# A change to a kernel

A Trainium2 kernel in raw Bass. Each change is traced through the code before it is run; then its result is given, and at the end why.

## The inputs

The reference program's inputs, by name, type and shape:

~~~text
x: float32 [3125, 256]
src: int32 [53125]
dst: int32 [53125]
L0_gnn_W: float32 [256, 256]
L0_gnn_att_src: float32 [4, 64]
L0_gnn_att_dst: float32 [4, 64]
L0_gnn_bias: float32 [256]
L0_ffn_router_w1: float32 [256, 128]
L0_ffn_router_b1: float32 [128]
L0_ffn_router_w2: float32 [128, 6]
L0_ffn_router_b2: float32 [6]
L0_ffn_expert_w1: float32 [6, 256, 256]
L0_ffn_expert_b1: float32 [6, 256]
L0_ffn_expert_w2: float32 [6, 256, 256]
L0_ffn_expert_b2: float32 [6, 256]
L0_ffn_expert_w3: float32 [6, 256, 256]
L0_ffn_expert_b3: float32 [6, 256]
~~~

## The kernel

This version passes the check below. Parts that the changes do not touch are left out, as marked.

~~~python
import concourse.bass as bass
from concourse import mybir
from collections import namedtuple
from contextlib import ExitStack
N, D, H, C = 3125, 256, 4, 64
NW, NP = 25, 125
E_IN = 53125
NT = 18
EC = 128 * NT
BLK = 8
NCOL = 416
NB_P = NCOL // BLK
# ... lines 13 to 15 left out
HC = C + 1
ROW = H * HC
K2 = D // 128
EX, RH = 6, 128
BIG = 1.0e30
EPS = 1e-5
SLOPE = 0.2
# ... lines 23 to 35 left out
NF = len(FFN)
N_FA = NF - 1
BEFORE_SPREAD, BEFORE_SUM, BEFORE_RUNS, BEFORE_MAXIMA = 2, 10, 17, NF - 2
PEX_AFTER, E2_AFTER = ("l1", 1), ("l2", 2)
Win = namedtuple("Win", "w q half")
# ... lines 41 to 44 left out
def gat_ffn(nc, x, src, dst, w_gnn, att_src, att_dst, gnn_bias, rw1, rb1, rw2, rb2,
            ew1, eb1, ew2, eb2, ew3, eb3, out):
    f32, bf16, i32, u32 = mybir.dt.float32, mybir.dt.bfloat16, mybir.dt.int32, mybir.dt.uint32
    ALU, ACT, AX = mybir.AluOpType, mybir.ActivationFunctionType, mybir.AxisListType
    ctx = ExitStack()
    with ctx:
        def sb(name, shape, dt=f32):
            return ctx.enter_context(nc.sbuf_tensor(name, shape, dt))
# ... lines 53 to 61 left out
        iota_n = sb("iota_n", [128, NP])
        wbase = sb("wbase", [128, NW + 1])
        pass_step = sb("pass_step", [1, NW])
        iota_e = sb("iota_e", [NP, 8])
# ... lines 66 to 79 left out
        X = work[0:NP, 0:NW * D].rearrange("p (t d) -> p t d", d=D)
        xw = sb("xw", [NP, 2, D])
        HS = sb("HS", [NP, NW, ROW + H])
# ... lines 83 to 88 left out
        MSG = work[:, NT * 128:NT * (128 + ROW)].rearrange("p (j r) -> p j r", r=ROW)
# ... lines 90 to 99 left out
        MAIN_T, EXTRA_T = pass_tiles("m"), pass_tiles("x")
        row_same = sb("row_same", [H, 256])
        row_pen = sb("row_pen", [H, 256])
        row_run = sb("row_run", [H, 256])
# ... lines 104 to 108 left out
        nval = sb("nval", [NP, 2, H])
# ... lines 110 to 112 left out
        lold = sb("lold", [NP, H])
        own = sb("own", [NP, H])
        fac = sb("fac", [NP, H])
        al = sb("al", [128, NT, H])
        lr = sb("lr", [128, NT, H])
        ev = sb("ev", [128, NT, H])
        st = sb("st", [NP, ROW])
        rden = sb("rden", [NP, H])
        gat = sb("gat", [NP, D])
        terms = sb("terms", [NP, EX + 3, D])
        xn = sb("xn", [NP, 2, D])
        stats = sb("stats", [NP, NW, 6])
        mean = sb("mean", [NP, NW])
        rs = sb("rs", [NP, NW])
        rv = sb("rv", [NP, NW])
        rt = sb("rt", [NP, NW])
        mv = sb("mv", [NP, 2])
        xT = sb("xT", [128, 2, K2, NP])
        rhid = sb("rhid", [RH, NP])
        h1 = sb("h1", [128, 2, K2, NP])
# ... lines 133 to 162 stand in the diff
        unsorted = sb("unsorted", [1, 1], i32)
        g_flat = G[0:NP, :, :, :].rearrange("p q j r -> p (q j r)")
        hs_flat = HS[:, :, :].rearrange("p w r -> p (w r)")
        keys_in = o_flat[0:NP, 0:SORT_KEYS].bitcast(i32)
        keys, key_no = hs_flat[:, 0:SORT_KEYS], hs_flat[:, SORT_KEYS:2 * SORT_KEYS]
        below = g_flat[:, NT * ROW:NT * ROW + SORT_KEYS]
        edge_no, rank, threshold, n_below, rank_i = (
            g_flat[:, 8 * ROW + i * SQ:8 * ROW + (i + 1) * SQ] for i in range(5))
        rank_i = rank_i.bitcast(i32)
        move_to = sb("move_to", [NP, 1], i32)
        move = sb("move", [NP, 2], i32)
# ... lines 174 to 206 left out
        s_chain = sem("s_chain")
        s_tick = sem("s_tick")
# ... lines 209 to 224 left out
        s_out = [sem("s_out0"), sem("s_out1")]
        s_x1 = sem("s_x1")
        s_piece = sem("s_piece")
        s_fa = sem("s_fa")
        s_fd = sem("s_fd")
        s_done = sem("s_done")
        s_lgm = sem("s_lgm")
        s_pex = sem("s_pex")
        s_gap = sem("s_gap")
        s_e2 = sem("s_e2")
        s_wts = sem("s_wts")
        Sems = namedtuple("Sems", "onehot ob turned ot cand row ends back mid mids nval spread old fac zed ev den "
                                  "msg agg merged")
        def pass_sems(s):
            return Sems(*[sem(f"s_{n}_{s}") for n in Sems._fields])
        MAIN_S, EXTRA_S = pass_sems("m"), pass_sems("x")
# ... lines 241 to 243 left out
        def row(t, w):
            return t[:, bass.ds(w, 1), :].rearrange("p a d -> p (a d)")
        def most_passes(eng):
            eng.wait_ge(s_plan, 1)
            return eng.value_load(plan[0:1, 2 * NW:2 * NW + 1], min_val=1, max_val=NW)
        def is_unsorted(eng):
            eng.wait_ge(s_order, 1)
            return eng.value_load(unsorted[0:1, 0:1], min_val=0, max_val=128)
        def extras(eng, most, x, w, body):
            with eng.If(most > 1):
                n = eng.value_load(plan[0:1, bass.ds(NW + w, 1)], min_val=1, max_val=NW)
                with eng.If(n > 1):
                    with eng.Fori(1, n) as c:
                        body(eng.snap(x), c)
                        eng.reg_add(x, x, 1)
        def windows(body):
            def run(eng):
                body(Win(0, 0, 0), False, True, True)
                with eng.Fori(0, (NW - 3) // 2) as i:
                    body(Win(i * 2 + 1, 1, i), True, True, True)
                    body(Win(i * 2 + 2, 0, i + 1), True, True, True)
                body(Win(NW - 2, 1, (NW - 2) // 2), True, True, False)
                body(Win(NW - 1, 0, (NW - 1) // 2), True, False, False)
            return run
        def val(eng, v):
            return v if isinstance(v, int) else eng.to_reg(v)
        def counter(eng, name):
            x = eng.alloc_register(name)
            eng.reg_mov(x, 0)
            return x
        @block.sync
        def _(sp):
# ... lines 276 to 278 left out
            def load_steps(steps):
                for c, d in steps:
                    for a, b in HALVES:
                        sp.dma_start(X[a:b, c:d, :], xv[a:b, c:d, :]).then_inc(s_x[c // X_STEP], 16)
# ... lines 283 to 287 left out
            sp.dma_start(edges[E_IN:E_PAD, :].rearrange("(p s) k -> p (s k)", p=3),
                         pads[:, :, :].rearrange("p s k -> p (s k)")).then_inc(s_edged, 16)
# ... lines 290 to 306 left out
            for c, d in STEPS:
                sp.wait_ge(s_hs, d)
                for a, b in HALVES:
                    sp.dma_start(tv[a:b, c:d, :], HS[a:b, c:d, 0:ROW]).then_inc(s_table, 16)
# ... lines 311 to 323 left out
            def window(v, prev, nxt, nxt2):
                if nxt2:
                    gathered, seen = val(sp, 16 * NT * (v.half + 1)), val(sp, v.w + 1)
                    e0 = first_edge(v.w + 2)
                    sp.wait_ge(s_gath[v.q], gathered)
                    sp.wait_ge(MAIN_S.onehot, seen)
                    load(e0, v.q)
                def extra(n, c):
                    e0 = first_edge(v.w)
                    start = nc.s_assert_within(e0 + c * (2 * EC), 0, 2 * BLK * NB, skip_runtime_bounds_check_because=
                                               "a pass starts before the window's last edge")
                    start, main, before = offset(start), val(sp, v.w + 1), val(sp, n + 1)
                    sp.wait_ge(MAIN_S.merged, main)
                    sp.wait_ge(EXTRA_S.merged, before)
                    sp.dma_start(XEI[:, :, :].rearrange("p j k -> p (j k)"),
                                 edge_list[bass.ds(start, 2 * EC)].rearrange("(p j) -> p j", p=128))\
                        .then_inc(s_xload, 16)
                extras(sp, most, x_no, v.w, extra)
                if nxt:
                    if prev:
                        used = val(sp, v.w)
                    at = offset((v.w + 1) * (NP * D))
                    if prev:
                        sp.wait_ge(s_x1, used)
                    load_x(at, 1 - v.q)
                if prev:
                    store(v.w - 1, 1 - v.q)
            def store(w, q):
                done, at = val(sp, w + 1), offset(w * (NP * D))
                sp.wait_ge(s_done, done)
                sp.dma_start(out_list[bass.ds(at, NP * D)].rearrange("(p d) -> p d", p=NP), yo[:, q, :]).then_inc(s_out[q], 16)
            def load_x(at, q):
                sp.dma_start(xw[:, q, :], x_list[bass.ds(at, NP * D)].rearrange("(p d) -> p d", p=NP)).then_inc(s_xw[q], 16)
            load(first_edge(0), 0)
            load(first_edge(1), 1)
            load_x(0, 0)
            windows(window)(sp)
            store(NW - 1, (NW - 1) % 2)
            sp.wait_ge(s_out[0], 16 * ((NW + 1) // 2))
            sp.wait_ge(s_out[1], 16 * (NW // 2))
            sp.wait_ge(s_table, 32 * len(STEPS))
        @block.gpsimd
        def _(pool):
            pool.memset(pads[:, :, 0:1], 0).then_inc(s_const, 1)
            pool.memset(pads[:, :, 1:2], PAD_DST).then_inc(s_const, 1)
# ... lines 369 to 376 left out
            def hold():
                pool.tensor_tensor(tick[:, :], tick[:, :], tick[:, :], ALU.mult).then_inc(s_tick, 1)
                pool.wait_ge(s_tick, 1)
                pool.sem_clear(s_tick)
# ... lines 381 to 388 left out
            with pool.If(is_unsorted(pool) > 0):
# ... lines 390 to 395 left out
                with pool.Fori(0, SQ) as s:
                    pool.tensor_copy(move_to[:, :], rank_i[:, bass.ds(s, 1)]).then_inc(s_tick, 1)
                    pool.tensor_copy(move[:, :], pairs_in[:, bass.ds(s, 1), :].rearrange("p a k -> p (a k)"))\
                        .then_inc(s_tick, 1)
                    pool.wait_ge(s_tick, 2)
                    pool.sem_clear(s_tick)
# ... lines 402 to 404 left out
                    hold()
                pool.tensor_tensor(tick[:, :], tick[:, :], tick[:, :], ALU.mult).then_inc(s_sorted, 1)
            most = most_passes(pool)
            x_no = counter(pool, "x_pool")
            pool.wait_ge(s_table, 32 * len(STEPS))
            def gather(idx, q, done):
                for j in range(NT):
# ... lines 412 to 417 stand in the diff
                    pool.wait_ge(s_load[1 - v.q], loaded)
                    hold()
                    if prev:
                        pool.wait_ge(MAIN_S.msg, used)
                        hold()
                    gather(EI[:, 1 - v.q, :, :], 1 - v.q, s_gath[1 - v.q])
                def extra(n, c):
                    pool.wait_ge(s_xload, (n + 1) * 16)
                    hold()
                    gather(XEI, v.q, s_xgath)
# ... lines 428 to 436 stand in the diff
            links = [0]
            def link(ins):
# ... lines 439 to 444 stand in the diff
            def settle():
                link(v_.memset(scrap[:, :], 0.0))
                relink()
            def relink():
                dve.sem_clear(s_chain)
                links[0] = 0
            def rsqrt(r, var, v, t):
                link(v_.tensor_scalar(v, var, EPS, None, ALU.add))
                link(v_.tensor_scalar(r.bitcast(i32), v.bitcast(i32), -0.5, 1597463007.0, ALU.mult, ALU.add))
                link(v_.tensor_scalar(v, v, -0.5, None, ALU.mult))
                for _ in range(3):
# ... lines 456 to 461 stand in the diff
                link(v_.tensor_copy(parts[1], left))
                return lambda: v_.tensor_tensor(parts[2], left, parts[1], ALU.subtract)
            dve.wait_ge(s_ein, 32)
            tell(v_.tensor_copy(pairs_in[:, :, 0], src_in), s_pairs, 1)
            tell(v_.tensor_copy(pairs_in[:, :, 1], dst_in), s_pairs, 2)
            for t in (MAIN_T, EXTRA_T):
                link(v_.memset(t["same"][:, 0:1], 0.0))
                link(v_.memset(t["first"][:, 0:1], 1.0))
# ... lines 470 to 476 stand in the diff
                for a in range(2):
                    link(v_.tensor_tensor(att_tmp[:, :, :], wk[:, :, 0:C], att[:, a, :, :], ALU.mult))
                    to = wk[:, :, C:HC].rearrange("p h c -> p (h c)") if a == 0 else wx[:, k, ROW:ROW + H]
                    tell(v_.tensor_reduce(to, att_tmp[:, :, :], AX.X, ALU.add), s_wx, 2 * k + a + 1)
# ... lines 481 to 483 left out
            tell(v_.tensor_reduce(descended[:, :], descents, AX.X, ALU.max), s_descents, 1)
            dve.wait_ge(s_descsum, 1)
            tell(v_.tensor_copy(unsorted[:, :], bank(2)[0:1, 0:1]), s_order, 1)
            relink()
            with dve.If(is_unsorted(dve) > 0):
                tell(v_.memset(rank, 0.0), s_keys_used, 1)
                dve.wait_ge(s_numbers, 2)
                with dve.Fori(0, SORT_CHUNKS) as c:
# ... lines 492 to 527 left out
            for i, (c, d) in enumerate(STEPS):
                dve.wait_ge(s_x[i], 32)
                for t in range(c, d):
                    v_.bn_stats(row(stats, t), row(X, t)).then_inc(s_stats, 1)
# ... lines 532 to 549 left out
            with dve.Fori(0, (NW - 2) // 4) as i:
# ... lines 551 to 557 left out
                    dve.wait_ge(s_xt0, t + 1)
                    normalise(t + 2, t % 2)
                keep_h(t, t % 2)
            most = most_passes(dve)
# ... lines 562 to 602 stand in the diff
            def runs(t, n, S):
                dve.wait_ge(S.back, n + 1)
                link(v_.tensor_copy(t["mid"][:, NT:NT + 2, :], p_back))
                parts = [t["mid_b"][:, :, s, :] for s in range(PARTS)]
                tell(split(parts, t["mid"][:, :, :], t["mid"][:, :, :])(), S.mid, n + 1)
            def maxima(w, n, first, S):
                hs = row(HS, w)
                a_dst = hs[:, ROW:ROW + H]
# ... lines 611 to 617 stand in the diff
                link(v_.scalar_tensor_tensor(nmax[:, :], cmid[:, 0:H], cnone[:, :], old, ALU.add, ALU.max))
                link(v_.tensor_tensor(cmax[:, :], nmax[:, :], a_dst, ALU.add))
                link(v_.scalar_tensor_tensor(nval[:, 1, :], cmax[:, :], SLOPE, cmax[:, :], ALU.mult, ALU.max))
# ... lines 621 to 655 stand in the diff
                if not first:
                    dve.wait_ge(S.merged, n + 2)
                    settle()
            def finish(w, q, half):
                dve.wait_ge(MAIN_S.merged, w + 1)
                s3 = st[:, :].rearrange("p (h c) -> p h c", c=HC)
                link(v_.tensor_scalar(rden[:, :], s3[:, :, C], 1e-16, None, ALU.add))
                link(v_.reciprocal(rden[:, :], rden[:, :]))
                link(v_.tensor_tensor(gat[:, :].rearrange("p (h c) -> p h c", c=C), s3[:, :, 0:C],
                                      rden[:, :].unsqueeze(2).broadcast_to([NP, H, C]), ALU.mult))
# ... lines 666 to 675 stand in the diff
            def route_logits(u):
                m = piece("logits")
                dve.wait_ge(s_piece, u * NF + m + 1)
                tell(v_.tensor_tensor(lg[:, :], bank(m)[0:NP, 0:EX], rb2_b[:, :], ALU.add), s_fd, u + 1)
                link(v_.tensor_reduce(lmx[:, :], lg[:, :], AX.X, ALU.max))
# ... lines 681 to 712 stand in the diff
                if prev:
                    route_best(w - 1)
                if nxt:
                    n = Win(w + 1, 1 - q, v.half + q)
                    dve.wait_ge(s_load[n.q], 16 * (n.half + 1))
                    edges_of(T, EI[:, n.q, :, :], O[:, n.q, :, :], n.w, n.w, S)
                if prev:
                    route_weights(w - 1)
                if nxt:
                    dve.wait_ge(s_gath[n.q], 16 * NT * (n.half + 1))
                    candidates(T, G[:, n.q, :, :], n.w, S)
                merge(w, w, True, S)
                def extra(n, c):
                    S, T = EXTRA_S, EXTRA_T
                    dve.wait_ge(s_xload, (n + 1) * 16)
                    edges_of(T, XEI, O[:, q, :, :], w, n, S)
                    dve.wait_ge(s_xgath, (n + 1) * (16 * NT))
                    candidates(T, G[:, q, :, :], n, S)
# ... lines 731 to 738 stand in the diff
                if nxt:
                    across(w + 1, S)
                finish(w, q, v.half)
                dve.wait_ge(s_x1, w + 1)
                if nxt:
# ... lines 744 to 754 stand in the diff
            dve.wait_ge(s_gath[0], 16 * NT)
            candidates(MAIN_T, G[:, 0, :, :], 0, MAIN_S)
            across(0, MAIN_S)
            runs(MAIN_T, 0, MAIN_S)
            maxima(0, 0, True, MAIN_S)
            body = window
            body(Win(0, 0, 0), False, True, True)
            body(Win(1, 1, 0), True, True, True)
            body(Win(2, 0, 1), True, True, True)
            with dve.Fori(1, (NW - 3) // 2) as i:
                body(Win(i * 2 + 1, 1, i), True, True, True)
                body(Win(i * 2 + 2, 0, i + 1), True, True, True)
            body(Win(NW - 2, 1, (NW - 2) // 2), True, True, False)
            body(Win(NW - 1, 0, (NW - 1) // 2), True, False, False)
# ... lines 769 to 775 stand in the diff
                return nc.scalar.activation(o, i, ACT.Copy)
            for k in range(K2):
                act.dma_start(wx[:, k, 0:ROW].rearrange("p (h c) -> p h c", c=HC)[:, :, 0:C],
                              w_gnn[128 * k:128 * k + 128, :].rearrange("p (h c) -> p h c", c=C))\
                    .then_inc(s_wg, 16)
            for a, v in enumerate((att_src, att_dst)):
                act.dma_start(att[:, a, :, :].rearrange("p h c -> p (h c)"),
                              v.rearrange("h c -> (h c)").partition_broadcast(128)).then_inc(s_wg, 16)
            act.dma_start(brows[0:2 * EX, :], eb1.rearrange("e (k p) -> (e k) p", p=128)).then_inc(s_wb, 16)
            act.dma_start(brows[2 * EX:4 * EX, :], eb2.rearrange("e (k p) -> (e k) p", p=128))\
                .then_inc(s_wb, 16)
            act.dma_start(brows[4 * EX:4 * EX + 1, :], rb1.unsqueeze(0)).then_inc(s_wb, 16)
# ... lines 788 to 798 left out
            copy(bcols[:, :], bank(0)[:, 0:4 * EX + 1]).then_inc(s_bc, 1)
# ... lines 800 to 809 left out
            def narrow(q, n, S):
                act.wait_ge(S.onehot, n + 1)
# ... lines 812 to 817 left out
            def factor(n, S):
                act.wait_ge(S.old, n + 1)
                nc.scalar.activation(fac[:, :], lold[:, :], ACT.Exp).then_inc(S.fac, 1)
            def exponentials(n, S):
                act.wait_ge(S.zed, n + 1)
                nc.scalar.activation(ev[:, :, :], lr[:, :, :], ACT.Exp).then_inc(S.ev, 1)
                act.wait_ge(S.ev, n + 1)
                copy(MSG[:, :, :].rearrange("p j (h c) -> p j h c", c=HC)[:, :, :, C],
                     ev[:, :, :]).then_inc(S.den, 1)
            def take(u, m):
                kind, e = FFN[m]
                act.wait_ge(s_piece, u * NF + m + 1)
                if kind == "turn":
                    ins = copy(xT[:, 0, :, :].rearrange("p k n -> p (k n)"), bank(m)[:, 0:K2 * NP])
                elif kind == "hidden":
                    ins = nc.scalar.activation(rhid[:, :], bank(m)[:, 0:NP], ACT.Relu,
                                               bias=bcols[:, 4 * EX:4 * EX + 1])
# ... lines 835 to 840 stand in the diff
                                               scale=wa[:, e:e + 1])
                else:
                    for f in range(K2):
                        to = h1[:, e % 2, f, :] if kind == "l1" else h2[:, e, f, :]
                        col = (2 * EX if kind == "l2" else 0) + 2 * e + f
                        ins = nc.scalar.activation(to, bank(m)[:, f * NP:(f + 1) * NP], ACT.Relu,
                                                   bias=bcols[:, col:col + 1])
                ins.then_inc(s_fa, 1)
            def takes(u, a, b):
                for m in range(a, b):
                    if FFN[m][0] != "logits":
# ... lines 852 to 858 stand in the diff
            def window(v, prev, nxt, nxt2):
                w = v.w
                if prev:
                    takes(w - 1, 0, BEFORE_SPREAD)
                exponentials(w, MAIN_S)
                factor(w, MAIN_S)
                if prev:
                    takes(w - 1, BEFORE_SPREAD, BEFORE_SUM)
                def extra(n, c):
                    narrow(v.q, n, EXTRA_S)
                    transposed(n, EXTRA_S)
                    exponentials(n, EXTRA_S)
                    factor(n, EXTRA_S)
                extras(act, most, x_no, w, extra)
                if nxt:
                    narrow(1 - v.q, w + 1, MAIN_S)
                    transposed(w + 1, MAIN_S)
                if prev:
                    takes(w - 1, BEFORE_SUM, NF)
# ... lines 878 to 882 left out
        def _(pe):
# ... lines 884 to 937 left out
            def to_row(t, n, S):
                pe.wait_ge(S.cand, n + 1)
                for k in range(2):
                    for v in range(2):
                        last = nc.tensor.transpose(p_row[:, v, k:256:2], t["cand"][:, k, v, :], ident[:, :])
                last.then_inc(S.row, 1)
# ... lines 944 to 949 left out
            def maxima(t, n, S):
                pe.wait_ge(S.mid, n + 1)
# ... lines 952 to 956 left out
            def spread(n, S):
                pe.wait_ge(S.nval, n + 1)
# ... lines 959 to 963 left out
            def aggregate(q, n, S):
                pe.wait_ge(S.msg, n + 1)
# ... lines 966 to 969 left out
            def pieces(u, a, b, first=False):
                for m in range(a, b):
# ... lines 972 to 974 left out
                    elif m >= 3:
                        pe.wait_ge(s_fa, u * N_FA + taken(m - 3))
                    elif m == 0 and not first:
                        pe.wait_ge(s_fa, u * N_FA)
                    ps = bank(m)
                    def ready(kind2, e2=0):
                        pe.wait_ge(s_fa, u * N_FA + taken(piece(kind2, e2)))
# ... lines 982 to 1000 left out
                    elif kind == "turn_w":
                        pe.wait_ge(s_wts, u + 1)
# ... lines 1003 to 1013 left out
            def window(v, prev, nxt, nxt2):
                w, q = v.w, v.q
                first = isinstance(w, int) and w == 1
                if prev:
                    pieces(w - 1, 0, BEFORE_SPREAD, first)
                spread(w, MAIN_S)
                if prev:
                    pieces(w - 1, BEFORE_SPREAD, BEFORE_SUM)
                aggregate(q, w, MAIN_S)
                def extra(n, c):
                    to_row(EXTRA_T, n, EXTRA_S)
                    transposed(n, EXTRA_S)
                    from_row(n, EXTRA_S)
                    maxima(EXTRA_T, n, EXTRA_S)
                    spread(n, EXTRA_S)
                    aggregate(q, n, EXTRA_S)
                extras(pe, most, x_no, w, extra)
                if nxt:
                    to_row(MAIN_T, w + 1, MAIN_S)
                    transposed(w + 1, MAIN_S)
                if prev:
                    pieces(w - 1, BEFORE_SUM, BEFORE_RUNS)
                if nxt:
                    from_row(w + 1, MAIN_S)
                if prev:
                    pieces(w - 1, BEFORE_RUNS, BEFORE_MAXIMA)
                if nxt:
                    maxima(MAIN_T, w + 1, MAIN_S)
                if prev:
                    pieces(w - 1, BEFORE_MAXIMA, NF)
            to_row(MAIN_T, 0, MAIN_S)
            transposed(0, MAIN_S)
            from_row(0, MAIN_S)
            maxima(MAIN_T, 0, MAIN_S)
            window(Win(0, 0, 0), False, True, True)
            window(Win(1, 1, 0), True, True, True)
            window(Win(2, 0, 1), True, True, True)
            with pe.Fori(1, (NW - 3) // 2) as i:
                window(Win(i * 2 + 1, 1, i), True, True, True)
                window(Win(i * 2 + 2, 0, i + 1), True, True, True)
            window(Win(NW - 2, 1, (NW - 2) // 2), True, True, False)
            window(Win(NW - 1, 0, (NW - 1) // 2), True, False, False)
            pieces(NW - 1, 0, NF)
_INS = ["x", "src", "dst", "L0_gnn_W", "L0_gnn_att_src", "L0_gnn_att_dst", "L0_gnn_bias", "L0_ffn_router_w1",
        "L0_ffn_router_b1", "L0_ffn_router_w2", "L0_ffn_router_b2", "L0_ffn_expert_w1", "L0_ffn_expert_b1",
        "L0_ffn_expert_w2", "L0_ffn_expert_b2", "L0_ffn_expert_w3", "L0_ffn_expert_b3"]
def kernel(**inputs):
    import numpy as _np
    import concourse.bacc as _bacc
# ... lines 1063 to 1070 left out
    args.append(nc.dram_tensor("out_0_dram", (N, D), _mybir.dt.float32, kind="ExternalOutput").ap())
# ... lines 1072 to 1074 left out
~~~

## The check

Each version is built for the chip and then run in the instruction-level simulator with its race detector on. The run must end, and the outputs must be finite and agree with the reference within bounds. A version can fail by a data race, a semaphore race, a deadlock, NaN or inf, wrong values, a read of memory that it has not written, or a refusal by the build. The simulator fills memory that was never written with NaN and refuses most reads of bytes that still belong to an earlier tile. The race detector takes semaphore waits and drains, with what follows from them, as order. Queue order serves between TensorE's matmuls and transposes, except in the row-tile case below; on another engine it does not order a compute instruction's write after an earlier compute instruction's read, whatever the distance. It also counts as data races, when nothing orders them, two engines on one PSUM bank and 32-partition quadrant, reads included; two matmuls from different row tiles of one tiling mode into one bank and quadrant; and two Pool instructions in which different Q7 cores both read or both write the same 16 partitions, the cores being counted from each operand's start partition. A wait on an engine's compute instruction covers its earlier compute instructions. Most reads of SBUF or PSUM bytes last written under another tensor's name are refused, padding included.

## Change 1, to the kernel above

~~~diff
--- before.py
+++ after.py
@@ -133,30 +133,31 @@
         h2 = sb("h2", [128, EX, K2, NP])
         lg = sb("lg", [NP, EX])
         lmx = sb("lmx", [NP, 1])
-        pex = sb("pex", [NP, EX])
+        pex = sb("pex", [NP, 8])
         psm = sb("psm", [NP, 1])
-        prob = sb("prob", [NP, 8])
         top = sb("top", [NP, 8])
         topi = sb("topi", [NP, 8], u32)
         topf = sb("topf", [NP, 2])
         gap = sb("gap", [NP, 1])
         e2 = sb("e2", [NP, 1])
-        pw = sb("pw", [NP, 2])
+        pw = sb("pw", [NP, 1])
         wa = sb("wa", [NP, 8])
         wb = sb("wb", [NP, 8])
         wT = sb("wT", [8, NP])
+        partial = sb("partial", [NP, 4, D])
         yo = sb("yo", [NP, 2, D])
         pairs_in = G[0:NP, 0, 0:4, :].rearrange("p a b -> p (a b)")[:, 0:2 * SQ].bitcast(i32).rearrange(
             "p (s k) -> p s k", k=2)
         src_in = G[0:NP, 1, 0:4, :].rearrange("p a b -> p (a b)")[:, 0:SQ].bitcast(i32)
         dst_in = G[0:NP, 1, 0:4, :].rearrange("p a b -> p (a b)")[:, SQ:2 * SQ].bitcast(i32)
         n_pad = E_PAD - E_IN
-        pads = sb("pads", [3, n_pad // 3, 2], i32)
         pairs = G[:, 0, 4:8, :].rearrange("p a b -> p (a b)")[:, 0:2 * NCOL].bitcast(i32).rearrange(
             "p (s k) -> p s k", k=2)
         o_flat = O[:, :, :, :].rearrange("p q j n -> p (q j n)")
         below_w = o_flat[:, 0:2 * NW * NB_P].rearrange("p (k w b) -> p k w b", k=2, b=NB_P)
         pass_of = o_flat[0:1, 0:NW * NW].rearrange("p (w c) -> p w c", c=NW)
+        pads = o_flat[0:3, 2 * NW * NB_P:2 * NW * NB_P + 2 * (n_pad // 3)].bitcast(i32).rearrange(
+            "p (s k) -> p s k", k=2)
         next_pair = sb("next_pair", [128, 2], i32)
         descents = o_flat[:, 0:NCOL]
         descended = sb("descended", [128, 1])
@@ -412,6 +413,22 @@
                     pool.indirect_dma_start(
                         G[:, q, j, :], None, table,
                         bass.IndirectOffsetOnAxis(ap=idx[:, j, 0:1], axis=0)).then_inc(done, 16)
+            def combine(u, q, half):
+                terms_in, kept = val(pool, (u + 1) * N_FA), half
+                if not (isinstance(half, int) and half == 0):
+                    kept = val(pool, half * 16)
+                    pool.wait_ge(s_out[q], kept)
+                    hold()
+                pool.wait_ge(s_fa, terms_in)
+                hold()
+                four = partial[:, :, :]
+                for n, (o, a, b) in enumerate((
+                        (four, terms[:, q:q + 4, :], terms[:, q + 4:q + 8, :]),
+                        (four[:, 0:2, :], four[:, 0:2, :], four[:, 2:4, :]))):
+                    pool.tensor_tensor(o, a, b, ALU.add).then_inc(s_tick, 1)
+                    pool.wait_ge(s_tick, n + 1)
+                pool.sem_clear(s_tick)
+                pool.tensor_tensor(yo[:, q, :], four[:, 0, :], four[:, 1, :], ALU.add).then_inc(s_done, 1)
             def window(v, prev, nxt, nxt2):
                 if nxt:
                     loaded, used = val(pool, 16 * (v.half + v.q + 1)), val(pool, v.w)
@@ -428,9 +445,21 @@
                     pool.wait_ge(EXTRA_S.msg, n + 1)
                     hold()
                 extras(pool, most, x_no, v.w, extra)
+                if not isinstance(v.w, int) or v.w >= 2:
+                    combine(v.w - 2, v.q, v.half - 1)
             pool.wait_ge(s_load[0], 16)
             gather(EI[:, 0, :, :], 0, s_gath[0])
-            windows(window)(pool)
+            window(Win(0, 0, 0), False, True, True)
+            window(Win(1, 1, 0), True, True, True)
+            window(Win(2, 0, 1), True, True, True)
+            window(Win(3, 1, 1), True, True, True)
+            window(Win(4, 0, 2), True, True, True)
+            with pool.Fori(2, (NW - 3) // 2) as i:
+                window(Win(i * 2 + 1, 1, i), True, True, True)
+                window(Win(i * 2 + 2, 0, i + 1), True, True, True)
+            window(Win(NW - 2, 1, (NW - 2) // 2), True, True, False)
+            window(Win(NW - 1, 0, (NW - 1) // 2), True, False, False)
+            combine(NW - 2, 1, (NW - 2) // 2)
         @block.vector
         def _(dve):
             v_ = nc.vector
@@ -439,6 +468,9 @@
                 links[0] += 1
                 ins.then_inc(s_chain, 1)
                 dve.wait_ge(s_chain, links[0])
+            def note(ins):
+                links[0] += 1
+                ins.then_inc(s_chain, 1)
             def tell(ins, done, n):
                 ins.then_inc(done, 1)
                 dve.wait_ge(done, n)
@@ -456,6 +488,13 @@
                     link(v_.tensor_tensor(t, r, r, ALU.mult))
                     link(v_.tensor_tensor(t, t, v, ALU.mult))
                     link(v_.scalar_tensor_tensor(r, t, 1.5, r, ALU.add, ALU.mult))
+            def rsqrt_column(r, var, v, t):
+                link(v_.tensor_scalar(v, var, EPS, None, ALU.add))
+                link(v_.tensor_scalar(r.bitcast(i32), v.bitcast(i32), -0.5, 1597463007.0, ALU.mult, ALU.add))
+                link(v_.tensor_scalar(v, v, -0.5, None, ALU.mult))
+                for _ in range(3):
+                    link(v_.scalar_tensor_tensor(t, r, r, v, ALU.mult, ALU.mult))
+                    link(v_.scalar_tensor_tensor(r, t, 1.5, r, ALU.add, ALU.mult))
             def split(parts, t, left):
                 link(v_.tensor_copy(parts[0], t))
                 link(v_.tensor_tensor(left, t, parts[0], ALU.subtract))
@@ -470,7 +509,7 @@
                 link(v_.memset(t["inside"][:, NT - 1:NT], 0.0))
             link(v_.memset(row_same[:, 0:1], 0.0))
             link(v_.memset(row_end[:, 255:256], 1.0))
-            tell(v_.memset(prob[:, EX:8], -1.0), EXTRA_S.merged, 1)
+            tell(v_.memset(pex[:, EX:8], -1.0), EXTRA_S.merged, 1)
             dve.wait_ge(s_wg, 64)
             for k in range(K2):
                 wk = wx[:, k, 0:ROW].rearrange("p (h c) -> p h c", c=HC)
@@ -562,41 +601,40 @@
             x_no = counter(dve, "x_dve")
             def edges_of(t, ei, o, w, n, S):
                 link(v_.tensor_scalar(t["dstf"][:, :], ei[:, :, 1], wbase[:, bass.ds(w, 1)], None, ALU.subtract))
-                tell(v_.tensor_tensor(o, iota_n[:, :].unsqueeze(1).broadcast_to([128, NT, NP]),
+                v_.tensor_tensor(o, iota_n[:, :].unsqueeze(1).broadcast_to([128, NT, NP]),
                                  t["dstf"][:, :].unsqueeze(2).broadcast_to([128, NT, NP]),
-                                 ALU.is_equal), S.onehot, n + 1)
+                                 ALU.is_equal).then_inc(S.onehot, 1)
+                note(v_.tensor_copy(t["cand"][:, :, 1, :],
+                                    t["dstf"][:, 0:NT:NT - 1].unsqueeze(2).broadcast_to([128, 2, H])))
                 link(v_.tensor_tensor(t["same"][:, 1:NT], t["dstf"][:, 1:NT], t["dstf"][:, 0:NT - 1],
                                       ALU.is_equal))
-                link(v_.tensor_scalar(t["pen"][:, :, :], t["same"][:, :].unsqueeze(1).broadcast_to([128, H, NT]),
+                note(v_.tensor_scalar(t["pen"][:, :, :], t["same"][:, :].unsqueeze(1).broadcast_to([128, H, NT]),
                                  -1.0, BIG, ALU.add, ALU.mult))
                 link(v_.tensor_tensor_scan(t["first"][:, 1:NT], t["same"][:, 1:NT], t["same"][:, 1:NT], 1.0,
                                            ALU.mult, ALU.mult))
+                note(v_.tensor_scalar(t["fa"][:, :, :],
+                                      t["first"][:, :].unsqueeze(1).broadcast_to([128, H, NT]),
+                                      -1.0, BIG, ALU.add, ALU.mult))
                 link(v_.tensor_scalar(t["inside"][:, 0:NT - 1], t["first"][:, 0:NT - 1], -1.0, None, ALU.add))
                 link(v_.scalar_tensor_tensor(t["inside"][:, 0:NT - 1], t["same"][:, 1:NT], -1.0,
                                              t["inside"][:, 0:NT - 1], ALU.add, ALU.mult))
             def candidates(t, g, n, S):
                 gv = g.rearrange("p j (h c) -> p h j c", c=HC)[:, :, :, C]
+                note(v_.tensor_copy(t["mid"][:, 0:NT, H], t["inside"][:, :]))
                 link(v_.tensor_copy(t["a"][:, :, :], gv))
                 flat = "p h j -> p (h j)"
+                note(v_.tensor_tensor(t["fa"][:, :, :], t["fa"][:, :, :], t["a"][:, :, :], ALU.add))
                 link(v_.tensor_tensor_scan(t["run"][:, :, :].rearrange(flat), t["pen"][:, :, :].rearrange(flat),
                                            t["a"][:, :, :].rearrange(flat), -BIG, ALU.add, ALU.max))
-                link(v_.tensor_scalar(t["fa"][:, :, :],
-                                      t["first"][:, :].unsqueeze(1).broadcast_to([128, H, NT]),
-                                      -1.0, BIG, ALU.add, ALU.mult))
-                link(v_.tensor_tensor(t["fa"][:, :, :], t["fa"][:, :, :], t["a"][:, :, :], ALU.add))
                 link(v_.tensor_copy(t["cand"][:, 1, 0, :], t["run"][:, :, NT - 1]))
-                link(v_.tensor_copy(t["cand"][:, :, 1, :],
-                                    t["dstf"][:, 0:NT:NT - 1].unsqueeze(2).broadcast_to([128, 2, H])))
-                tell(v_.tensor_reduce(t["cand"][:, 0, 0, :], t["fa"][:, :, :], AX.X, ALU.max), S.cand, n + 1)
+                v_.tensor_reduce(t["cand"][:, 0, 0, :], t["fa"][:, :, :], AX.X, ALU.max).then_inc(S.cand, 1)
                 link(v_.tensor_tensor(t["mid"][:, 0:NT, 0:H], t["run"][:, :, :].rearrange("p h j -> p j h"),
                                  t["inside"][:, :].unsqueeze(2).broadcast_to([128, NT, H]), ALU.mult))
-                link(v_.tensor_copy(t["mid"][:, 0:NT, H], t["inside"][:, :]))
             def across(n, S):
                 dve.wait_ge(S.row, n + 1)
                 values, nodes = p_row[:, 0, :], p_row[:, 1, :]
-                link(v_.tensor_copy(row_run[:, :], nodes))
-                link(v_.tensor_tensor(row_same[:, 1:256], row_run[:, 1:256], row_run[:, 0:255], ALU.is_equal))
-                link(v_.tensor_scalar(row_pen[:, :], row_same[:, :], -1.0, BIG, ALU.add, ALU.mult))
+                link(v_.tensor_tensor(row_same[:, 1:256], nodes[:, 1:256], nodes[:, 0:255], ALU.is_equal))
+                note(v_.tensor_scalar(row_pen[:, :], row_same[:, :], -1.0, BIG, ALU.add, ALU.mult))
                 link(v_.tensor_scalar(row_end[:, 0:255], row_same[:, 1:256], -1.0, 1.0, ALU.mult, ALU.add))
                 link(v_.tensor_tensor_scan(row_run[:, :], row_pen[:, :], values, -BIG, ALU.add, ALU.max))
                 tell(v_.tensor_tensor(row_run[:, :], row_run[:, :], row_end[:, :], ALU.mult), S.ends, n + 1)
@@ -611,7 +649,7 @@
                 old = hs[:, 0:ROW].rearrange("p (h c) -> p h c", c=HC)[:, :, C] if first else nmax[:, :]
                 if not first:
                     link(v_.tensor_copy(lold[:, :], nval[:, 1, :]))
-                link(v_.tensor_copy(nval[:, 0, :], a_dst))
+                note(v_.tensor_copy(nval[:, 0, :], a_dst))
                 dve.wait_ge(S.mids, n + 1)
                 link(v_.tensor_reduce(cmid[:, :], p_mid.rearrange("p (s c) -> p c s", s=PARTS), AX.X, ALU.add))
                 link(v_.tensor_scalar(cnone[:, :], cmid[:, H:H + 1], -1.0, BIG, ALU.add, ALU.mult))
@@ -621,35 +659,36 @@
                 lo = split([nval_b[:, s, :, :] for s in range(PARTS)], nval[:, :, :], nv[:, :, :])
                 relink()
                 lo().then_inc(S.nval, 1)
-            def rescale(w, n, first, S):
+            def exponents(t, w, n, first, S):
+                hs = row(HS, w)
+                a_src = hs[:, 0:ROW].rearrange("p (h c) -> p h c", c=HC)[:, :, C]
                 if first:
-                    hs = row(HS, w)
-                    a_src = hs[:, 0:ROW].rearrange("p (h c) -> p h c", c=HC)[:, :, C]
                     link(v_.tensor_tensor(own[:, :], a_src, hs[:, ROW:ROW + H], ALU.add))
-                    link(v_.scalar_tensor_tensor(lold[:, :], own[:, :], SLOPE, own[:, :], ALU.mult, ALU.max))
-                tell(v_.tensor_tensor(lold[:, :], lold[:, :], nval[:, 1, :], ALU.subtract), S.old, n + 1)
-            def exponents(t, n, S):
+                    note(v_.scalar_tensor_tensor(lold[:, :], own[:, :], SLOPE, own[:, :], ALU.mult, ALU.max))
                 dve.wait_ge(S.spread, n + 1)
                 link(v_.tensor_reduce(spd[:, :, :, :].rearrange("p j k h -> p j (k h)"),
                                       p_spread.rearrange("p j s c -> p j c s"), AX.X, ALU.add))
+                v_.tensor_tensor(lold[:, :], lold[:, :], nval[:, 1, :], ALU.subtract).then_inc(S.old, 1)
                 link(v_.tensor_tensor(al[:, :, :], t["a"][:, :, :].rearrange("p h j -> p j h"),
                                       spd[:, :, 0, :], ALU.add))
                 link(v_.scalar_tensor_tensor(lr[:, :, :], al[:, :, :], SLOPE, al[:, :, :], ALU.mult, ALU.max))
                 link(v_.tensor_tensor(lr[:, :, :], lr[:, :, :], spd[:, :, 1, :], ALU.subtract))
-                tell(v_.tensor_scalar(lr[:, :, :], lr[:, :, :], 0.0, None, ALU.min), S.zed, n + 1)
+                v_.tensor_scalar(lr[:, :, :], lr[:, :, :], 0.0, None, ALU.min).then_inc(S.zed, 1)
             def messages(g, n, S):
                 dve.wait_ge(S.ev, n + 1)
-                tell(v_.tensor_tensor(MSG[:, :, :].rearrange("p j (h c) -> p (j h) c", c=HC)[:, :, 0:C],
+                v_.tensor_tensor(MSG[:, :, :].rearrange("p j (h c) -> p (j h) c", c=HC)[:, :, 0:C],
                                  g.rearrange("p j (h c) -> p (j h) c", c=HC)[:, :, 0:C],
                                  ev[:, :, :].rearrange("p j h -> p (j h)").unsqueeze(2)
-                                 .broadcast_to([128, NT * H, C]), ALU.mult), S.msg, n + 1)
+                                 .broadcast_to([128, NT * H, C]), ALU.mult).then_inc(S.msg, 1)
             def merge(w, n, first, S):
                 dve.wait_ge(S.fac, n + 1)
                 s3 = st[:, :].rearrange("p (h c) -> p h c", c=HC)
                 old = row(HS, w)[:, 0:ROW].rearrange("p (h c) -> p h c", c=HC) if first else s3
-                link(v_.tensor_tensor(s3, old, fac[:, :].unsqueeze(2).broadcast_to([NP, H, HC]), ALU.mult))
+                n_c = C if first else HC
                 if first:
-                    link(v_.tensor_copy(s3[:, :, C], fac[:, :]))
+                    note(v_.tensor_copy(s3[:, :, C], fac[:, :]))
+                link(v_.tensor_tensor(s3[:, :, 0:n_c], old[:, :, 0:n_c],
+                                      fac[:, :].unsqueeze(2).broadcast_to([NP, H, n_c]), ALU.mult))
                 relink()
                 dve.wait_ge(S.agg, n + 1)
                 v_.tensor_tensor(st[:, :], st[:, :], p_sum, ALU.add).then_inc(S.merged, 1)
@@ -666,10 +705,12 @@
                 link(v_.tensor_tensor(gat[:, :], gat[:, :], gbias[:, :], ALU.add))
                 dve.wait_ge(s_xw[q], 16 * (half + 1))
                 x1 = terms[:, q * (EX + 2), :]
+                if not (isinstance(w, int) and w < 2):
+                    dve.wait_ge(s_done, w - 1)
                 link(v_.scalar_tensor_tensor(x1, gat[:, :], 0.0, xw[:, q, :], ALU.max, ALU.add))
                 link(v_.bn_stats(stats[:, 0, :], x1))
                 link(v_.bn_aggr(mv[:, :], stats[:, 0, :]))
-                rsqrt(rs[:, 0:1], mv[:, 1:2], rv[:, 0:1], rt[:, 0:1])
+                rsqrt_column(rs[:, 0:1], mv[:, 1:2], rv[:, 0:1], rt[:, 0:1])
                 relink()
                 v_.tensor_scalar(xn[:, 0, :], x1, mv[:, 0:1], rs[:, 0:1],
                                  ALU.subtract, ALU.mult).then_inc(s_x1, 1)
@@ -681,32 +722,32 @@
                 tell(v_.tensor_scalar(lg[:, :], lg[:, :], lmx[:, :], None, ALU.subtract), s_lgm, u + 1)
             def route_best(u):
                 dve.wait_ge(s_pex, u + 1)
-                link(v_.tensor_reduce(psm[:, :], pex[:, :], AX.X, ALU.add))
-                link(v_.reciprocal(psm[:, :], psm[:, :]))
-                link(v_.tensor_scalar(prob[:, 0:EX], pex[:, :], psm[:, :], None, ALU.mult))
-                link(v_.max(top[:, :], prob[:, :]))
-                link(v_.max_index(topi[:, :], top[:, :], prob[:, :]))
-                tell(v_.tensor_tensor(gap[:, :], top[:, 1:2], top[:, 0:1], ALU.subtract), s_gap, u + 1)
-                link(v_.tensor_copy(topf[:, :], topi[:, 0:2]))
+                note(v_.tensor_reduce(psm[:, :], pex[:, 0:EX], AX.X, ALU.add))
+                link(v_.max(top[:, :], pex[:, :]))
+                note(v_.reciprocal(psm[:, :], psm[:, :]))
+                note(v_.max_index(topi[:, :], top[:, :], pex[:, :]))
+                link(v_.tensor_tensor(gap[:, :], top[:, 1:2], top[:, 0:1], ALU.subtract))
+                note(v_.tensor_copy(topf[:, :], topi[:, 0:2]))
+                v_.tensor_tensor(gap[:, :], gap[:, :], psm[:, :], ALU.mult).then_inc(s_gap, 1)
             def route_weights(u):
+                link(v_.tensor_scalar(wb[:, :], iota_e[:, :], topf[:, 0:1], None, ALU.is_equal))
                 dve.wait_ge(s_e2, u + 1)
-                link(v_.tensor_scalar(pw[:, 0:1], e2[:, :], 1.0, None, ALU.add))
-                link(v_.reciprocal(pw[:, 0:1], pw[:, 0:1]))
-                link(v_.tensor_tensor(pw[:, 1:2], e2[:, :], pw[:, 0:1], ALU.mult))
-                link(v_.tensor_scalar(wa[:, :], iota_e[:, :], topf[:, 0:1], pw[:, 0:1], ALU.is_equal, ALU.mult))
-                link(v_.tensor_scalar(wb[:, :], iota_e[:, :], topf[:, 1:2], pw[:, 1:2], ALU.is_equal, ALU.mult))
-                tell(v_.tensor_tensor(wa[:, :], wa[:, :], wb[:, :], ALU.add), s_wts, u + 1)
-            def combine(u, q, half):
-                dve.wait_ge(s_fa, (u + 1) * N_FA)
-                if half is not None:
-                    dve.wait_ge(s_out[q], 16 * half)
+                note(v_.tensor_scalar(pw[:, :], e2[:, :], 1.0, None, ALU.add))
+                link(v_.tensor_scalar(wa[:, :], iota_e[:, :], topf[:, 1:2], e2[:, :], ALU.is_equal, ALU.mult))
+                note(v_.reciprocal(pw[:, :], pw[:, :]))
+                link(v_.tensor_tensor(wa[:, :], wa[:, :], wb[:, :], ALU.add))
+                tell(v_.tensor_scalar(wa[:, :], wa[:, :], pw[:, :], None, ALU.mult), s_wts, u + 1)
+            def combine_last():
+                u, q = NW - 1, (NW - 1) % 2
+                dve.wait_ge(s_fa, NW * N_FA)
+                dve.wait_ge(s_done, NW - 1)
+                dve.wait_ge(s_out[q], 16 * (u // 2))
                 v_.tensor_reduce(yo[:, q, :], terms[:, q:q + EX + 2, :].rearrange("p s d -> p d s"), AX.X,
                                  ALU.add).then_inc(s_done, 1)
             def window(v, prev, nxt, nxt2):
                 w, q = v.w, v.q
                 S, T = MAIN_S, MAIN_T
-                exponents(T, w, S)
-                rescale(w, w, True, S)
+                exponents(T, w, w, True, S)
                 if prev:
                     route_logits(w - 1)
                 messages(G[:, q, :, :], w, S)
@@ -731,8 +772,7 @@
                     across(n, S)
                     runs(T, n, S)
                     maxima(w, n, False, S)
-                    exponents(T, n, S)
-                    rescale(w, n, False, S)
+                    exponents(T, w, n, False, S)
                     messages(G[:, q, :, :], n, S)
                     merge(w, n, False, S)
                 extras(dve, most, x_no, w, extra)
@@ -744,11 +784,6 @@
                     runs(T, w + 1, S)
                 if nxt:
                     maxima(w + 1, w + 1, True, S)
-                if prev:
-                    first_use = isinstance(v.half, int) and (w - 1) < 2
-                    combine(w - 1, 1 - q, None if first_use else prev_half(v))
-            def prev_half(v):
-                return v.half if v.q else v.half - 1
             dve.wait_ge(s_wb, 16 * 7)
             dve.wait_ge(s_load[0], 16)
             edges_of(MAIN_T, EI[:, 0, :, :], O[:, 0, :, :], 0, 0, MAIN_S)
@@ -769,7 +804,7 @@
             route_logits(NW - 1)
             route_best(NW - 1)
             route_weights(NW - 1)
-            combine(NW - 1, (NW - 1) % 2, (NW - 1) // 2)
+            combine_last()
         @block.scalar
         def _(act):
             def copy(o, i):
@@ -835,6 +870,8 @@
                 elif kind == "turn_w":
                     ins = copy(wT[:, :], bank(m)[0:8, 0:NP])
                 elif kind == "bias3":
+                    if not (isinstance(u, int) and u == 0):
+                        act.wait_ge(s_done, u)
                     ins = copy(terms[:, 1, :], bank(m)[0:NP, 0:D])
                 elif kind == "l3":
                     ins = nc.scalar.activation(terms[:, 2 + e, :], bank(m)[0:NP, 0:D], ACT.Copy,
@@ -852,7 +889,7 @@
                         take(u, m)
                     if FFN[m] == PEX_AFTER:
                         act.wait_ge(s_lgm, u + 1)
-                        nc.scalar.activation(pex[:, :], lg[:, :], ACT.Exp).then_inc(s_pex, 1)
+                        nc.scalar.activation(pex[:, 0:EX], lg[:, :], ACT.Exp).then_inc(s_pex, 1)
                     if FFN[m] == E2_AFTER:
                         act.wait_ge(s_gap, u + 1)
                         nc.scalar.activation(e2[:, :], gap[:, :], ACT.Exp).then_inc(s_e2, 1)
~~~

### Trace

1. Hunks in order.
- Buffers: `pex` grows to 8 columns, `prob` goes, `pw` shrinks to 1, `partial` [NP,4,D] is new, and `pads` moves from its own tensor into columns of `o_flat`.
- Pool: `combine` is new, called for u = w-2 at the end of window w, with windows 0 to 4 peeled. It touches `terms`, `partial`, `yo`, `s_fa`, `s_out`, `s_tick` and `s_done`.
- Vector helpers: `note` increments `s_chain` without a wait; `rsqrt_column` is new; the -1 memset moves to `pex[:, EX:8]`.
- `edges_of`, `candidates`, `across`, `maxima`: some links become notes, the `fa` and `cand` work moves, and `across` reads `nodes` directly from `p_row`.
- `rescale` folds into `exponents`; `messages` loses its own wait; `merge` splits columns; `finish` waits `s_done`; routing is rewritten.
- Vector combine leaves the window and `combine_last` remains. Scalar waits `s_done` before bias3 and writes `pex[:, 0:EX]`.

2. Do `pads` overlap live bytes? `below_w` takes 2*25*52 = 2600 columns. E_PAD, and with it n_pad, is left out, but the pads start at column 2600. They are clear of `below_w`, `pass_of` (625) and `descents` (416). `keys_in` ends at SORT_KEYS, whose value is left out, as are the waits around its load, so nothing is concluded for that branch. The one-hot write to O waits `s_load[0]`, whose edge load comes after edge preparation; the exact wait is left out.

3. Combine slots. `terms` has 9 slots. q=0 takes 0..7, with x1 in 0; q=1 takes 1..8, with x1 in 8; bias is in 1 and experts in 2..7. The first add gives four sums from eight, then two, then one. Correct. Window 2 calls combine(0,0,0), window 3 combine(1,1,0), window 4 combine(2,0,1), which waits `s_out[0] >= 16`. Loop i=2, w=5: combine(3,1,1) waits `s_out[1] >= 16`. Window 24 gives combine(22,0,11), then the tail gives combine(23,1,11). `s_done` reaches 24, and `combine_last` waits `s_done, NW - 1` = 24 before its increment to 25. The counts agree.

4. Can the next combine write `partial` while the last add of the old one reads it? The Pool queue alone would not order that. `hold()` after `wait_ge(s_fa, ...)` waits on a later Pool instruction, and a wait covers earlier ones. Closed.

5. Does the delayed combine make a cycle? In window w, finish waits `s_done >= w-1`, which is combine(w-2) in Pool window w. That needs `s_fa >= (w-1)*N_FA`, from Scalar window w-1. Sync window w issues the edge load and `load_x` before `store(w-1)`, so Pool window w+1 can proceed to combine(w-1). Scalar bias3 of u=w-1 waits `s_done >= w-1`; Pool reaches that after its extras of window w. Scalar would be stuck only if bias3 stood below index 10. The FFN list is left out, but bias3 is tied to the routing weights, which come after l2 of expert 2. No cycle is shown.

6. Removed Vector wait on `s_fa`: what else did it protect? `wa` is rewritten after `wait_ge(s_e2, u + 1)`, and that Scalar instruction is later than the l3 reads of u-1. `wb` is rewritten earlier, but only Vector reads it. x1 is guarded by `dve.wait_ge(s_done, w - 1)`: w=2 waits 1, w=3 waits 2. `terms[:, 1, :]` is guarded by Scalar's wait.

7. Notes in the edge chain. `fa` is noted in `edges_of` and linked by `inside`. Its in-place add is noted and covered by the link on the scan before the reduce. `row_pen` is covered by the link on `row_end`. `lold` is noted and covered by the link on `spd`. `st` column C is noted and the following link covers it. `nval[:, 0, :]` is covered by the `cmid` link. The unwaited `lr`, `lold` and MSG writes are read by other engines behind S.zed, S.old and S.msg.

8. `across`: `v_.tensor_tensor(row_same[:, 1:256], nodes[:, 1:256], nodes[:, 0:255], ALU.is_equal)`. `p_row` is written by `nc.tensor.transpose`, so it is PSUM, and both tensor inputs now lie there. The Trainium skill's PSUM page says a VectorE instruction may take at most one tensor input from PSUM, and that the second is read as zeros with no error. The removed `tensor_copy` into `row_run` kept this legal. Node equality would become a comparison with zero, so runs across partitions break and the maxima with them. This is a real fault. The page gives no error for it, so whether the builder refuses it is not shown.

9. Routing values. The gap is (top1-top0)*psm with psm the reciprocal, which equals the old probability gap. The weights are (onehot0 + e2*onehot1)/(1+e2), as before. The pads in `pex` are -1 against positive exponentials. The values hold.

10. Routing order. `note(v_.tensor_reduce(psm...))` is covered by the link on `max`; `topi` is covered by the link on `gap`. Then `note(v_.tensor_copy(topf[:, :], topi[:, 0:2]))` and the `s_gap` multiply are issued with no Vector wait. `route_weights` begins with `link(v_.tensor_scalar(wb[:, :], iota_e[:, :], topf[:, 0:1], ...))`. Is there a wait between them?
- Middle window, w=10: `edges_of` runs between and its first link waits for the noted copy. Ordered.
- Window 24: `nxt` is False, so `route_best(23)` is followed directly by `route_weights(23)`. The wait on `s_e2` comes only after the `wb` instruction. No wait lies between the `topf` write and its read.
- Tail: `route_best(NW - 1)` then `route_weights(NW - 1)`, the same.
The VectorE page says the pipeline drain does not make a same-engine read-after-write safe. The one multiply in between carries no wait. This is an unordered write and read of `topf`, on every input.

11. `rsqrt_column` passes `r` as a [P,1] scalar, which is legal, and each step is linked. Pool operands are all SBUF. Space grows by about 4 KiB of `partial` and shrinks by the old `pads` and `prob`.

12. Ranking. Two faults stand: the `topf` read in window 24 and in the tail with no wait, and two PSUM inputs in `across`. The second would be met first only if the build refuses it; otherwise it shows in the final comparison, after the race detector has seen `topf`. On the printed lines the forecast is a data race on `topf`, with a build refusal over the PSUM operands as the nearest alternative.

Verdict before the run: it fails with a data race (chance of passing: 12 in 100).

### Result

The version was refused by the build.

~~~text
AssertionError: tensor_tensor: in0 and in1 cannot both be in PSUM; an instruction reads at most one non-scalar input from PSUM (copy one to SBUF first)
  line 1109, in kernel: gat_ffn(nc, *args)
  line 463, in gat_ffn: @block.vector
  line 792, in _: across(0, MAIN_S)
  line 636, in across: link(v_.tensor_tensor(row_same[:, 1:256], nodes[:, 1:256], nodes[:, 0:255], ALU.is_equal))
~~~

## Trying a fix

Step 8 found it: line 636, reached from `across(0, MAIN_S)` at line 792, gives in0 and in1 both from PSUM through `nodes`. The copy into `row_run` is restored. Step 10's unwaited `topf`, a separate printed fault behind the refusal, becomes a link.

~~~diff
--- before.py
+++ after.py
@@ -634,5 +634,6 @@
                 dve.wait_ge(S.row, n + 1)
                 values, nodes = p_row[:, 0, :], p_row[:, 1, :]
-                link(v_.tensor_tensor(row_same[:, 1:256], nodes[:, 1:256], nodes[:, 0:255], ALU.is_equal))
+                link(v_.tensor_copy(row_run[:, :], nodes))
+                link(v_.tensor_tensor(row_same[:, 1:256], row_run[:, 1:256], row_run[:, 0:255], ALU.is_equal))
                 note(v_.tensor_scalar(row_pen[:, :], row_same[:, :], -1.0, BIG, ALU.add, ALU.mult))
                 link(v_.tensor_scalar(row_end[:, 0:255], row_same[:, 1:256], -1.0, 1.0, ALU.mult, ALU.add))
@@ -728,5 +729,5 @@
                 note(v_.max_index(topi[:, :], top[:, :], pex[:, :]))
                 link(v_.tensor_tensor(gap[:, :], top[:, 1:2], top[:, 0:1], ALU.subtract))
-                note(v_.tensor_copy(topf[:, :], topi[:, 0:2]))
+                link(v_.tensor_copy(topf[:, :], topi[:, 0:2]))
                 v_.tensor_tensor(gap[:, :], gap[:, :], psm[:, :], ALU.mult).then_inc(s_gap, 1)
             def route_weights(u):
~~~

The comparison reads only SBUF, and the scan overwrites `row_run` after linked readers. The `topf` link orders its read in window 24 and the tail. Both links count up from the same `s_chain` total and every later `relink` still follows a wait; no space is added. What remains is the rest of the change, never yet run: left-out lines around `pads`, Pool's combine order and space could hide a fault, but the printed counts agree. Chance of passing: 80 in 100.

The patched version passed the check.

The run confirms that the build accepts the patched version and that the check passes; it was not run on a chip. The patch cures the fault and gives up one saved copy in `across`. The `topf` link was not tested alone, so the race is not proven by a run; it also makes the multiply for `s_gap` wait. The wait cycle through `store`, `s_xload` and `combine` stands in the printed lines and remains to be mended.

## Why change 1 failed

The rule that decides is that a VectorE instruction reads at most one non-scalar input from PSUM; the message and the Trainium skill's PSUM page both give it. Two shifted views of `p_row` count as two inputs. Before the change the copy protected the comparison, since both views were then read from `row_run` in SBUF. The later `tensor_tensor_scan` takes only `values` from PSUM, which the rule allows.

On a chip. The build refuses this version, so no program exists and nothing reaches a chip.

The trace in hindsight. Step 8 found the cause, but step 12 ranked it second: "would be met first only if the build refuses it". It took the skill page's silent zeros as doubt about the builder. The check lists a refusal by the build as a failure, and the build comes before any simulated race, so the refusal should have led.

The `topf` fault of step 10 is sound by the printed lines as a race that the check would count, but no run showed it: the refusal came first, and the patched version mended both places at once.

Step 5 closed too early. It let Pool window w+1 proceed and ignored `extras(pool, ...)`, which stands before `combine` there. Sync window w waits in `store(w - 1)` for `s_done` to reach w, which `combine(w-1)` gives in Pool window w+1. If window w+1 has an extra pass, Pool first waits for `s_xload`, which sync issues only in window w+1. With w=2 and an extra pass in window 3, sync and Pool wait on each other for ever. No run showed this, and the patched version keeps these lines, so its pass does not clear inputs with such a pass.

To carry over. When a change removes a copy out of PSUM and reads the PSUM view directly, count the non-scalar PSUM inputs of each VectorE instruction that now reads it; two shifted slices of one tensor count as two. Rank such an illegal operand ahead of any race, since the build comes first.
